# A change to a kernel

A Trainium2 kernel in Tile for eight cores. Each change is traced through the code before it is run; then its result is given, and at the end why.

## The inputs

From the reference program:

~~~python
kernel_name = 'mk_adaln_d1_jaxref_r4_c38039'
~~~

The reference program's inputs, by name, type and shape, before any split over the cores:

~~~text
L0_attn_x: bfloat16 [8, 1024, 256]
L0_attn_W_in: bfloat16 [768, 256]
L0_attn_W_out: bfloat16 [256, 256]
L0_ffn_routing_W: bfloat16 [8, 256]
L0_ffn_expert_bias: bfloat16 [8]
L0_ffn_sW1: bfloat16 [256, 128]
L0_ffn_sb1: bfloat16 [128]
L0_ffn_sW2: bfloat16 [128, 256]
L0_ffn_sb2: bfloat16 [256]
L0_ffn_rW1: bfloat16 [8, 256, 128]
L0_ffn_rb1: bfloat16 [8, 128]
L0_ffn_rW2: bfloat16 [8, 128, 256]
L0_ffn_rb2: bfloat16 [8, 256]
L0_c: bfloat16 [8, 256]
L0_wmod: bfloat16 [256, 1536]
~~~

## The kernel

This version passes the check below.

~~~python
import einops
import numpy as np
import concourse.tile as tile
from concourse import mybir
from concourse.kernels.custom_comms.operand import get_peer_info
from concourse.libnrt import PhysicalAddress
from concourse.replica_groups import logical_to_physical_core_id
F32 = mybir.dt.float32
BF = mybir.dt.bfloat16
F16 = mybir.dt.float16
A = mybir.AluOpType
AF = mybir.ActivationFunctionType
AX = mybir.AxisListType
ET = mybir.EngineType
CORES = ("core_a", "core_b", "hbm")
P = 128
def input_shard_spec():
    return {"L0_attn_x": (CORES, None, None), "L0_c": (CORES, None)}
def _root(arm):
    rank = arm.logical % 8
    root = logical_to_physical_core_id(arm.logical - rank, arm.node_id_4)
    return rank, get_peer_info(arm.pa, PhysicalAddress.from_phys(root % 128, node_id=arm.node_id_4))
def _kappa():
    j = np.arange(6, dtype=np.float32)
    alpha = (j + 1.0) ** (-1.5)
    tail = np.flip(np.cumsum(np.flip(alpha)))
    beta = np.concatenate([np.zeros(1, np.float32), tail[1:]])
    beta = (beta / beta.sum()).astype(np.float64)
    return [float(v) for v in (4 * beta[2], 4 * beta[4], beta[1], 16 * beta[3], beta[5])]
TABLES = {"s": "silu_and_others", "e": "natural_log_exp_and_others"}
class View:
    def __init__(self, lt, idx, chain):
        self.lt, self.idx, self.chain = lt, idx, chain
    def _n(self, f, c):
        return View(self.lt, f(self.idx), self.chain + [c])
    def __getitem__(self, k):
        return self._n(lambda a: a[k], lambda ap: ap[k])
    def rearrange(self, p, **kw):
        return self._n(lambda a: einops.rearrange(a, p, **kw), lambda ap: ap.rearrange(p, **kw))
    def unsqueeze(self, d):
        return self._n(lambda a: np.expand_dims(a, d), lambda ap: ap.unsqueeze(d))
    def to_broadcast(self, s):
        return self._n(lambda a: np.broadcast_to(a, s), lambda ap: ap.to_broadcast(s))
    @property
    def free(self):
        return int(np.prod(self.idx.shape[1:]))
    def span(self):
        i = self.idx
        return int(i.min()), int(i.max())
    def ap(self):
        r = self.lt.base
        for c in self.chain:
            r = c(r)
        return r
class LT:
    def __init__(self, tag, shape, dtype, name):
        self.tag, self.shape, self.dtype, self.name = tag, shape, dtype, name
        self.uses, self.log, self.base, self.slot = [], [], None, None
        n = int(np.prod(shape[1:]))
        self.n = n
        self.bank = 512 if dtype == F32 else 1024
        self.full = np.broadcast_to(np.arange(n, dtype=np.int32).reshape([1] + list(shape[1:])), shape)
    def __getitem__(self, k):
        return View(self, self.full, [])[k]
class Op:
    __slots__ = ("eng", "fn", "cost", "prio", "deps", "lts", "idx", "lat", "start", "end", "ndep", "succ", "tab", "name", "stage", "cols")
class Sched:
    LAT = 0.17
    def __init__(self):
        self.ops, self.tags, self.lts, self.base_prio, self.step = [], {}, [], 0.0, 0.0
        self.lt_psum = set()
    def tag(self, name, pool, bufs, n, dtype, psum=False):
        self.tags[name] = dict(pool=pool, bufs=bufs, n=n, dtype=dtype, psum=psum, tiles=[])
    def tile(self, tag, shape, dtype, name=None, pool=None):
        if tag not in self.tags:
            self.tag(tag, pool, 1, int(np.prod(shape[1:])), dtype)
        lt = LT(tag, list(shape), dtype, name or tag)
        self.lts.append(lt)
        return lt
    stage = None
    def at(self, prio, step=0.01, stage=None):
        self.stage = stage or prio
        self.base_prio, self.step = prio, step
    def add(self, eng, fn, cost, reads, writes, lat=None, name=None):
        o = Op()
        o.eng, o.fn, o.cost, o.lat = eng, fn, cost, self.LAT if lat is None else lat
        o.tab = None
        o.name, o.stage = name, self.stage
        o.prio = self.base_prio
        self.base_prio += self.step
        o.idx = len(self.ops)
        deps, lts = {}, []
        for v, w in [(v, False) for v in reads] + [(v, True) for v in writes]:
            lo, hi = v.span()
            for j, l2, h2, w2 in v.lt.log:
                if (w or w2) and lo <= h2 and l2 <= hi and j != o.idx:
                    deps[j] = deps.get(j, False) or w2
                elif w and w2 and eng == "PE" and self.ops[j].eng == "PE" and lo // v.lt.bank == l2 // v.lt.bank:
                    deps[j] = True
            if v.lt not in lts:
                lts.append(v.lt)
        for v, w in [(v, False) for v in reads] + [(v, True) for v in writes]:
            lo, hi = v.span()
            v.lt.log.append((o.idx, lo, hi, w))
        for t in lts:
            t.uses.append(o.idx)
        o.deps, o.lts = deps, lts
        self.ops.append(o)
        return o
    TICK = 3.413
    FILL = 1e9
    SWITCH = 0.5
    def count(self, t, cols):
        k = int(t / self.TICK)
        self.ticks[k] = self.ticks.get(k, 0) + cols
        self.cols.append((t, cols))
    def window(self, t):
        return sum(c for u, c in self.cols[-60:] if u > t - self.TICK)
    def pe_time(self, t, cols):
        warm = self.ticks.get(int(t / self.TICK) - 1, 0) >= 3060
        return cols / (1950.0 if warm else 1200.0)
    def schedule(self):
        self.ticks, self.cols, self.table = {}, [], None
        for o in self.ops:
            o.end = None
        ops = self.ops
        for o in ops:
            o.succ, o.ndep = [], len(o.deps)
        for o in ops:
            for j in o.deps:
                ops[j].succ.append(o.idx)
        remaining = {id(t): len(t.uses) for t in self.lts}
        slots = {n: [0.0] * t["bufs"] for n, t in self.tags.items()}
        efree, ready, order = {}, {}, []
        avail = {}
        for o in ops:
            if o.ndep == 0:
                avail[o.idx] = 0.0
        hold = {n: [None] * t["bufs"] for n, t in self.tags.items()}
        left = len(ops)
        queue = {n: [] for n in self.tags}
        for t in self.lts:
            if t.uses:
                queue[t.tag].append(t)
        for q in queue.values():
            q.sort(key=lambda t: ops[t.uses[0]].prio)
        def head(n):
            q = queue[n]
            while q[0].slot is not None:
                q.pop(0)
            return q[0]
        while left:
            best = None
            per = {}
            for i, rt in avail.items():
                o = ops[i]
                s = max(rt, efree.get(o.eng, 0.0))
                ok = True
                for t in o.lts:
                    if t.slot is None:
                        fr = [slots[t.tag][k] for k in range(len(slots[t.tag])) if hold[t.tag][k] is None]
                        if not fr or (len(fr) == 1 and head(t.tag) is not t):
                            ok = False
                            break
                        s = max(s, min(fr))
                if ok:
                    if o.tab and o.tab != self.table:
                        s = max(s, efree.get(o.eng, 0.0) + 1.3) + self.SWITCH
                    per.setdefault(o.eng, []).append((s, o.prio, i))
            if not per:
                raise RuntimeError("stuck: " + str([(ops[i].idx, [t.name for t in ops[i].lts]) for i in avail]))
            for e, l in per.items():
                m = min(x[0] for x in l)
                c = min((x for x in l if x[0] <= m + self.EPS), key=lambda x: (x[1], x[0]))
                if best is None or c[0] < best[0]:
                    best = c
            s, _, i = best
            o = ops[i]
            del avail[i]
            for t in o.lts:
                if t.slot is None:
                    k = min((k for k in range(len(slots[t.tag])) if hold[t.tag][k] is None), key=lambda k: slots[t.tag][k])
                    t.slot = k
                    hold[t.tag][k] = t
            if o.tab and o.tab != self.table:
                s -= self.SWITCH
            if o.eng == "PE":
                f = efree.get("PE", 0.0)
                if self.fill_from.end is not None and f < self.fill_from.end + 0.3:
                    f = max(f, self.fill_from.end + 0.3)
                while self.fill_from.end is not None and f + 0.2 < s and self.window(f) < self.FILL:
                    c = self.pe_time(f, 128)
                    self.count(f + c, 96)
                    order.append(None)
                    f += c
                    s = max(s, f)
                o.start = s
                o.end = s + max(self.pe_time(s, o.cost * 1e3), 0.04)
                self.count(o.end, o.cols)
            elif o.tab and o.tab != self.table:
                self.table = o.tab
                order.append(o.tab)
                o.start, o.end = s, s + o.cost
            else:
                o.start, o.end = s, s + o.cost
            efree[o.eng] = o.end
            order.append(o)
            left -= 1
            for t in o.lts:
                remaining[id(t)] -= 1
                if remaining[id(t)] == 0:
                    hold[t.tag][t.slot] = None
                    slots[t.tag][t.slot] = max(ops[u].end + ops[u].lat for u in t.uses)
            for j in o.succ:
                q = ops[j]
                q.ndep -= 1
                if q.ndep == 0:
                    r = 0.0
                    for d, raw in q.deps.items():
                        p = ops[d]
                        if p.eng == q.eng:
                            r = max(r, p.end + (0.0 if p.eng == "PE" else 0.13 if p.lat <= self.LAT else p.lat))
                        else:
                            r = max(r, p.end + p.lat)
                    avail[j] = r
        self.order = order
        self.span = max(o.end for o in order if isinstance(o, Op))
        self.nfill = sum(o is None for o in order)
        return self.span
    def emit(self):
        for n, t in self.tags.items():
            for k in range(t["bufs"]):
                t["tiles"].append(t["pool"].tile([P, t["n"]], t["dtype"], name=f"{n}_{k}"))
        for t in self.lts:
            if t.slot is None:
                continue
            g = self.tags[t.tag]
            b = g["tiles"][t.slot][:]
            if t.dtype != g["dtype"]:
                b = b.bitcast(t.dtype)
            b = b[0 : t.shape[0], 0 : t.n]
            if len(t.shape) > 2:
                names = "abcdef"[: len(t.shape) - 1]
                b = b.rearrange("p (" + " ".join(names) + ") -> p " + " ".join(names), **{c: s for c, s in zip(names, t.shape[1:])})
            t.base = b
        for o in self.order:
            if isinstance(o, str):
                self.load_table(TABLES[o])
            else:
                (o.fn if o else self.filler)()
class Eng:
    def __init__(self, sched, key, obj):
        self._s, self._k, self._o = sched, key, obj
    def __getattr__(self, m):
        def call(*args, **kw):
            views = [a for a in list(args) + list(kw.values()) if isinstance(a, View)]
            out = kw.get("out", args[0] if args else None)
            writes = [out] if isinstance(out, View) else []
            reads = [v for v in views if v is not out]
            cost, lat = _cost(self._k, m, args, kw, out, reads, self._s)
            obj = self._o
            def fn():
                a = [x.ap() if isinstance(x, View) else x for x in args]
                k = {n: (x.ap() if isinstance(x, View) else x) for n, x in kw.items()}
                getattr(obj, m)(*a, **k)
            o = self._s.add(self._k, fn, cost, reads, writes, lat, f"{m}:{out.lt.name if isinstance(out, View) else None}")
            if self._k == "PE":
                mv = args[2] if m == "matmul" else args[1]
                o.cols = (args[2].free if m == "matmul" else out.free) * (4 if mv.lt.dtype == F32 else 1)
            return o
        return call
def _cost(k, m, args, kw, out, reads, sch):
    ps = lambda v: isinstance(v, View) and sch.tags[v.lt.tag]["psum"]
    if m == "dma_start":
        v = out if isinstance(out, View) else reads[0]
        by = v.free * v.idx.shape[0] * (4 if v.lt.dtype == F32 else 2)
        return 0.1 + by / 330e3, 2.0
    n = out.free
    if k == "PE":
        mv = args[2] if m == "matmul" else args[1]
        f4 = mv.lt.dtype == F32
        cols = args[2].free if m == "matmul" else out.free
        c = max(cols, 64) / 1e3
        return (max(0.4, 4 * c) if f4 else c), 0.2
    n = max([n] + [v.free for v in reads if v.idx.shape[0] == out.idx.shape[0]]) if m in ("tensor_reduce", "bn_stats", "max") else n
    anyps = ps(out) or any(ps(v) for v in reads)
    allbf = all(v.lt.dtype in (BF, F16) for v in reads + [out])
    if k == "ACT":
        aps = sum(isinstance(kw.get(q), View) for q in ("scale", "bias"))
        return (0.83 * n + (50 if anyps else 93) + 93 * aps + 60) / 1e3, None
    if k == "DVE":
        if m == "reciprocal":
            r = 6.3
        elif m in ("scalar_tensor_tensor", "tensor_reduce", "bn_stats", "max", "bn_aggr"):
            r = 1.04
        elif anyps:
            r = 1.04
        elif m in ("tensor_tensor", "tensor_sub"):
            r = 0.52 if allbf else 1.04
        else:
            r = 0.26 if allbf else 0.52
        return (r * n + 70) / 1e3, None
    if kw.get("op") == A.pow:
        return 0.35 + 0.16 * n, None
    r = {"tensor_tensor": 2.07 if allbf else 2.24, "tensor_scalar": 3.5, "tensor_copy": 0.95, "memset": 0.95}.get(m, 2.2)
    return (r * n + 70) / 1e3, None
OFF = {'A1': -2.01, 'A2': 2.96, 'A3': 11.77, 'F1': 17.9, 'F2': 26.78, 'PER': 8.93, 'S0': -13.23, 'S1': -11.11, 'S2': 10.56, 'S3': 21.31}
def build(ins, outs, nc, consts, send):
    R = Sched()
    R.EPS = 0.05
    sb, ps = "sb", "ps"
    kap = _kappa()
    clip = float(np.float32(1.0 - 1e-6))
    V, S, G, T = (Eng(R, k, o) for k, o in (("DVE", nc.vector), ("ACT", nc.scalar), ("Pool", nc.gpsimd), ("PE", nc.tensor)))
    D = Eng(R, "SP", nc.sync)
    DA = Eng(R, "ACT", nc.scalar)
    for b in range(3):
        R.tag(f"C{b}", ps, 1, 512, F32, psum=True)
    R.tag("p", ps, 3, 512, F32, psum=True)
    R.tag("y", ps, 2, 512, F32, psum=True)
    def w(name, shape, dtype):
        return R.tile(name, shape, dtype, pool=sb)
    def psum(shape, dtype, name, tag="p"):
        return R.tile(tag, shape, dtype, name)
    def many(tag, bufs, shape, dtype):
        R.tag(tag, sb, bufs, int(np.prod(shape[1:])), dtype)
    x = w("x", [P, 8, 256], BF)
    ccol = w("ccol", [P, 2], BF)
    cst = w("cst", [P, 3, P], BF)
    wmod = w("wmod", [P, 2, 1536], BF)
    win = w("win", [P, 6, 256], BF)
    wout = w("wout", [P, 2, 256], BF)
    rwn = w("rwn", [8, 256], BF)
    ebr = w("ebr", [1, 8], BF)
    b1n = w("b1n", [9, P], BF)
    b2n = w("b2n", [9, 256], BF)
    w1 = w("w1", [P, 2, 9, P], BF)
    w2 = w("w2", [P, 9, 256], BF)
    xsrc = ins["L0_attn_x"][:, :, :].rearrange("a (j p) d -> p (a j) d", p=P)
    wms = ins["L0_wmod"][:, :].rearrange("(k p) e -> p k e", p=P)
    wis = ins["L0_attn_W_in"][:, :].rearrange("(t p) d -> p t d", p=P)
    R.at(OFF["S0"], stage="S0")
    D.dma_start(x[:, 0:2, :], xsrc[:, 0:2, :])
    DA.dma_start(ccol[:], ins["L0_c"][:, :].rearrange("a (k p) -> p (a k)", p=P))
    DA.dma_start(cst[:], consts[:, :].rearrange("p (m s) -> p m s", s=P))
    DA.dma_start(wmod[:, :, 0:512], wms[:, :, 0:512])
    D.dma_start(win[:, 0:4, :], wis[:, 0:4, :])
    D.dma_start(win[:, 4:6, :], wis[:, 4:6, :])
    D.dma_start(x[:, 2:4, :], xsrc[:, 2:4, :])
    D.dma_start(wmod[:, :, 512:1536], wms[:, :, 512:1536])
    D.dma_start(wout[:], ins["L0_attn_W_out"][:, :].rearrange("(t p) d -> p t d", p=P))
    D.dma_start(rwn[:], ins["L0_ffn_routing_W"][:, :])
    D.dma_start(ebr[:], ins["L0_ffn_expert_bias"][:].unsqueeze(0))
    D.dma_start(b1n[0:8, :], ins["L0_ffn_rb1"][:, :])
    D.dma_start(b1n[8:9, :], ins["L0_ffn_sb1"][:].unsqueeze(0))
    D.dma_start(b2n[0:8, :], ins["L0_ffn_rb2"][:, :])
    D.dma_start(b2n[8:9, :], ins["L0_ffn_sb2"][:].unsqueeze(0))
    for k in range(2):
        D.dma_start(w1[:, k, 0:8, :], ins["L0_ffn_rW1"][:, k * P : (k + 1) * P, :].rearrange("e p h -> p e h"))
    D.dma_start(w1[:, :, 8, :], ins["L0_ffn_sW1"][:, :].rearrange("(k p) h -> p k h", p=P))
    D.dma_start(w2[:, 0:8, :], ins["L0_ffn_rW2"][:, :, :].rearrange("e h d -> h e d"))
    D.dma_start(w2[:, 8, :], ins["L0_ffn_sW2"][:, :])
    D.dma_start(x[:, 4:8, :], xsrc[:, 4:8, :])
    idb = cst[:, 2, :]
    half = w("half", [P, 2], F32)
    V.memset(half[:, 0:1], -0.5)
    V.memset(half[:, 1:2], 0.5)
    bm1 = w("bm1", [P, 3], F32)
    for n, v in enumerate((-1.0, -2.5, -0.75)):
        V.memset(bm1[:, n : n + 1], v)
    brow = w("brow", [P, 768], F16)
    onesb = w("onesb", [P, P], F16)
    V.memset(brow[:], 0.0)
    V.memset(onesb[:], 0.0)
    V.memset(onesb[0:3, :], 1.0)
    V.memset(onesb[32:35, :], 1.0)
    SA = w("SA", [P, 10, 5, 32], F32)
    V.memset(SA[:, 0:2, :, :], 0.0)
    ones = w("ones", [P, P], F32)
    V.memset(ones[:], 1.0)
    KAP2 = w("KAP2", [P, 2, 5, 16], F32)
    for b in range(5):
        V.memset(KAP2[:, :, b, :], kap[b])
    onesq = ones
    I32 = w("I32", [P, P], F32)
    U32 = w("U32", [P, P], F32)
    L32 = w("L32", [P, P], F32)
    V.tensor_copy(I32[:], idb)
    def split3(dst, src, tmp):
        V.tensor_copy(dst[0], src)
        V.tensor_sub(tmp, src, dst[0])
        V.tensor_copy(dst[1], tmp)
        V.tensor_sub(tmp, tmp, dst[1])
        V.tensor_copy(dst[2], tmp)
    sc = w("sc", [P, 2], F32)
    sc3 = w("sc3", [P, 3, 2], BF)
    tmp2 = w("tmp2", [P, 2], F32)
    S.activation(sc[:], ccol[:], AF.Silu).tab = "s"
    split3([sc3[:, i, :] for i in range(3)], sc[:], tmp2[:])
    modc = w("modc", [P, 10], F32)
    ca1, cb1, sbc = modc[:, 2:4], modc[:, 8:10], modc[:, 6:8]
    def mods(m0, m1):
        mp = psum([P, 10, 3], F32, "mp")
        for m in range(m0, m1):
            for t in range(2):
                for k in range(2):
                    T.matmul(mp[:, 2 * m + t, :], wmod[:, k, m * 256 + t * P : m * 256 + t * P + P], sc3[:, :, k], start=(k == 0), stop=(k == 1))
        V.tensor_reduce(modc[:, 2 * m0 : 2 * m1], mp[:, 2 * m0 : 2 * m1, :], axis=AX.X, op=A.add)
    mods(0, 2)
    V.tensor_scalar(ca1, ca1, 1.0, None, op0=A.add)
    WT = w("WT", [P, 2, 768], BF)
    for k in range(2):
        wtp = psum([P, 512], BF, "wtp")
        for t in range(4):
            T.transpose(wtp[:, t * P : (t + 1) * P], win[:, t, k * P : (k + 1) * P], idb)
        S.activation(WT[:, k, 0:512], wtp[:], AF.Copy, scale=0.25)
    wvp = psum([P, 2, 2, P], BF, "wvp")
    for k in range(2):
        for t in range(2):
            T.transpose(wvp[:, k, t, :], win[:, 4 + t, k * P : (k + 1) * P], idb)
    S.copy(WT[:, :, 512:768], wvp[:].rearrange("p k t q -> p k (t q)"))
    sa3 = w("sa3", [P, 3, 2], BF)
    split3([sa3[:, i, :] for i in range(3)], modc[:, 0:2], tmp2[:])
    for n0, n1 in ((0, 512), (512, 768)):
        brp = psum([3, 512], F32, "brp")
        for k in range(2):
            T.matmul(brp[:, 0 : n1 - n0], sa3[:, :, k], WT[:, k, n0:n1], start=(k == 0), stop=(k == 1))
        S.copy(brow[0:3, n0:n1], brp[:, 0 : n1 - n0])
        V.tensor_tensor(brow[32:35, n0:n1], brp[:, 0 : n1 - n0], brow[0:3, n0:n1], op=A.subtract)
    zz = w("zz", [P, P], BF)
    V.memset(zz[:], 0.0)
    fill_ready = R.ops[-1]
    CB = [R.tile(f"C{b}", [P, 512], F32) for b in range(3)]
    T.matmul(CB[2][:, 416:512], zz[:], zz[:, 0:96], start=True, stop=True, skip_group_check=True)
    fill_ready = R.ops[-1]
    R.at(OFF["S1"], stage="S1")
    V.tensor_copy(U32[:], cst[:, 0, :])
    V.tensor_copy(L32[:], cst[:, 1, :])
    C16 = w("C16", [P, 5, 2, P], F16)
    for b in range(5):
        V.tensor_scalar(C16[:, b, :, :], cst[:, 0:2, :], kap[b], None, op0=A.mult)
    R.at(OFF["S2"], stage="S2")
    mods(2, 5)
    V.tensor_scalar(cb1, cb1, 1.0, None, op0=A.add)
    def gate(dst, src, n, wd):
        a, s = w(f"ga_{n}", [P, wd], F32), w(f"gs_{n}", [P, wd], F32)
        S.activation(a[:], src, AF.Abs)
        V.tensor_scalar(a[:], a[:], 0.25, None, op0=A.max)
        V.tensor_scalar(s[:], src, 0.0, 2.0, op0=A.is_ge, op1=A.mult)
        V.scalar_tensor_tensor(dst, s[:], -1.0, a[:], op0=A.add, op1=A.mult)
    gac = w("gac", [P, 2], F32)
    gate(gac[:], modc[:, 4:6], "a", 2)
    WoG = w("WoG", [P, 2, 256], BF)
    WoT = w("WoT", [P, 2, 256], BF)
    for t in range(2):
        V.tensor_scalar(WoG[:, t, :], wout[:, t, :], gac[:, t : t + 1], None, op0=A.mult)
    wop = psum([P, 2, 256], BF, "wop")
    for c in range(2):
        for t in range(2):
            T.transpose(wop[:, c, t * P : (t + 1) * P], WoG[:, t, c * P : (c + 1) * P], idb)
    S.copy(WoT[:], wop[:])
    rwT = w("rwT", [P, 2, 8], F32)
    rwc = w("rwc", [P, 2, 8], F32)
    rwp = psum([P, 2, 8], BF, "rwp")
    for k in range(2):
        T.transpose(rwp[:, k, :], rwn[:, k * P : (k + 1) * P], idb[0:8, 0:8])
    V.tensor_copy(rwT[:], rwp[:])
    for k in range(2):
        V.tensor_scalar(rwc[:, k, :], rwT[:, k, :], cb1[:, k : k + 1], None, op0=A.mult)
    mnp = psum([P, 8], F32, "mnp")
    for k in range(2):
        T.matmul(mnp[:], ones[:], rwc[:, k, :], start=(k == 0), stop=(k == 1))
    for k in range(2):
        V.scalar_tensor_tensor(rwc[:, k, :], mnp[:], -1.0 / 256, rwc[:, k, :], op0=A.mult, op1=A.add)
    tmp16 = w("tmp16", [P, 2, 8], F32)
    R1 = w("R1", [P, 2, 2, 8], BF)
    R2 = w("R2", [P, 2, 2, 8], BF)
    def split2(dst, src):
        V.tensor_copy(dst[:, :, 0, :], src)
        V.tensor_tensor(tmp16[:], src, dst[:, :, 0, :], op=A.subtract)
        V.tensor_copy(dst[:, :, 1, :], tmp16[:])
    split2(R1, rwc[:])
    WoF = w("WoF", [P, 2, 256], F32)
    V.tensor_copy(WoF[:], WoG[:])
    r2p = psum([P, 2, 8], F32, "r2p")
    for c in range(2):
        for t in range(2):
            T.matmul(r2p[:, c, :], WoF[:, t, c * P : (c + 1) * P], rwc[:, t, :], start=(t == 0), stop=(t == 1))
    r2s = w("r2s", [P, 2, 8], F32)
    V.tensor_copy(r2s[:], r2p[:])
    split2(R2, r2s[:])
    sbb = w("sbb", [P, 2, P], F32)
    for k in range(2):
        V.tensor_scalar(sbb[:, k, :], ones[:], sbc[:, k : k + 1], None, op0=A.mult)
    eb32 = w("eb32", [1, 8], F32)
    V.tensor_copy(eb32[:], ebr[:])
    c8p = psum([P, 8], F32, "c8p")
    for k in range(2):
        T.matmul(c8p[:], sbb[:, k, :], rwT[:, k, :], start=(k == 0), stop=False)
    T.matmul(c8p[:], ones[0:1, :], eb32[:], start=False, stop=True)
    cst8 = w("cst8", [P, 8], F32)
    V.tensor_copy(cst8[:], c8p[:])
    R.at(OFF["S3"], stage="S3")
    scb = w("scb", [P, 3, 2, P], BF)
    for i in range(3):
        for k in range(2):
            V.tensor_scalar(scb[:, i, k, :], ones[:], sc3[:, i, k : k + 1], None, op0=A.mult)
    gp = psum([P, 256], F32, "gp")
    for i in range(3):
        for k in range(2):
            T.matmul(gp[:], scb[:, i, k, :], wmod[:, k, 1280:1536], start=(i + k == 0), stop=(i + k == 3))
    gbr = w("gbr", [P, 256], F32)
    gbb = w("gbb", [P, 256], F32)
    S.copy(gbr[:], gp[:])
    gate(gbb[:], gbr[:], "b", 256)
    b1p = psum([P, 16], BF, "b1p")
    b1 = w("b1", [P, 9], F32)
    T.transpose(b1p[:, 0:9], b1n[:], idb[0:9, 0:9])
    V.tensor_copy(b1[:], b1p[:, 0:9])
    b2g = w("b2g", [P, 256], BF)
    V.memset(b2g[:], 0.0)
    V.tensor_tensor(b2g[0:9, :], b2n[:], gbb[0:9, :], op=A.mult)
    sel = w("sel", [P, 8, P], BF)
    for e in range(8):
        V.tensor_copy(sel[:, e, :], cst[:, 2, e : e + 1].to_broadcast([P, P]))
    w2g = w("w2g", [P, 9, 256], BF)
    for e in (8, 0, 1, 2, 3, 4, 5, 6, 7):
        G.tensor_tensor(w2g[:, e, :], w2[:, e, :], gbb[:], op=A.mult)
    xT = w("xT", [P, 2, 1024], BF)
    oT = w("oT", [P, 2, 1024], BF)
    Cs = [CB[b // 2][:, (b % 2) * 256 : (b % 2) * 256 + 256] for b in range(5)]
    Cd = CB[2][:, 256:416]
    many("st", 2, [P, 2, 6], F32)
    many("mv", 2, [P, 2, 2], F32)
    many("rr", 2, [P, 2], F32)
    many("hn", 2, [P, 512], F32)
    many("hi", 2, [P, 512], F16)
    many("lo", 2, [P, 512], F16)
    many("B", 2, [P, 5120], F32)
    many("Z", 1, [P, 1024], F32)
    many("um", 1, [P, 1024], F32)
    many("vb", 2, [P, 512], BF)
    many("Pv", 3, [P, 2560], BF)
    many("H", 3, [P, 512], F32)
    many("Sq", 2, [P, 160], F32)
    many("Qp", 2, [P, 2560], BF)
    many("dn", 2, [P, 160], F32)
    many("rd", 2, [P, 32], F32)
    many("o", 2, [P, 512], BF)
    many("r2", 2, [P, 2], F32)
    many("nm2", 2, [P, 2], F32)
    many("h2", 2, [P, 512], BF)
    many("h2T", 2, [P, 512], BF)
    many("sm", 6, [P, 16], F32)
    many("mx", 2, [P, 16], F32)
    cfxs = [w(f"cfx{n}", [P, 2, P], BF) for n in range(2)]
    for q in cfxs:
        V.memset(q[:], 0.0)
        V.memset(q[:, :, 8:9], 1.0)
    many("cfT", 2, [P, 256], BF)
    many("hd", 5, [P, 512], BF)
    many("mine", 2, [P, 512], BF)
    st8 = {}
    def stats(src, st, mv, t):
        V.bn_stats(st[:, t, :], src)
        V.bn_aggr(mv[:, t, :], st[:, t, :])
    def rsqrt(dst_, var, n):
        V.tensor_scalar(dst_, var, 1e-5, None, op0=A.add)
        G.tensor_tensor(dst_, dst_, half[:, 0:1].to_broadcast([P, n]), op=A.pow)
    fl = dict(skip_group_check=True)
    def A1(i):
        d = st8.setdefault(i, {})
        st = R.tile("st", [P, 2, 6], F32)
        mv = R.tile("mv", [P, 2, 2], F32)
        rr = R.tile("rr", [P, 2], F32)
        hn = R.tile("hn", [P, 2, 256], F32)
        hi = R.tile("hi", [P, 2, 256], F16)
        lo = R.tile("lo", [P, 2, 256], F16)
        for t in range(2):
            stats(x[:, 2 * i + t, :], st, mv, t)
        rsqrt(rr[:], mv[:, :, 1], 2)
        for t in range(2):
            V.tensor_scalar(hn[:, t, :], x[:, 2 * i + t, :], mv[:, t, 0:1], rr[:, t : t + 1], op0=A.subtract, op1=A.mult)
        hT = psum([P, 2, 256], F32, "hT")
        for t in range(2):
            for k in range(2):
                T.transpose(hT[:, k, t * P : (t + 1) * P], hn[:, t, k * P : (k + 1) * P], I32[:])
        for k in range(2):
            S.activation(hi[:, k, :], hT[:, k, :], AF.Copy, scale=ca1[:, k : k + 1])
            V.scalar_tensor_tensor(lo[:, k, :], hT[:, k, :], ca1[:, k : k + 1], hi[:, k, :], op0=A.mult, op1=A.subtract)
        d.update(hi=hi, lo=lo)
    def A2(i):
        d = st8[i]
        hi, lo = d["hi"], d["lo"]
        B = R.tile("B", [P, 5, 2, 512], F32)
        Z = R.tile("Z", [P, 2, 512], F32)
        um = R.tile("um", [P, 2, 512], F32)
        vb = R.tile("vb", [P, 2, 256], BF)
        for t in range(2):
            ts = slice(t * P, (t + 1) * P)
            qk = psum([P, 512], F32, "qk")
            T.matmul(qk[:], onesb[:], brow[:, 0:512], start=True, stop=False)
            for k in range(2):
                T.matmul(qk[:], hi[:, k, ts], WT[:, k, 0:512], start=False, stop=False)
                T.matmul(qk[:], lo[:, k, ts], WT[:, k, 0:512], start=False, stop=(k == 1))
            V.tensor_scalar(B[:, 2, t, :], qk[:], clip, -clip, op0=A.min, op1=A.max)
            S.activation(B[:, 0, t, :], B[:, 2, t, :], AF.Square)
        vp = psum([P, 2, 256], F32, "vp")
        for t in range(2):
            ts = slice(t * P, (t + 1) * P)
            T.matmul(vp[:, t, :], onesb[:], brow[:, 512:768], start=True, stop=False)
            for k in range(2):
                T.matmul(vp[:, t, :], hi[:, k, ts], WT[:, k, 512:768], start=False, stop=(k == 1))
        S.copy(vb[:], vp[:])
        S.activation(um[:], B[:, 0, :, :], AF.Identity, bias=bm1[:, 2:3])
        S.activation(Z[:], B[:, 0, :, :], AF.Square, scale=4.0, bias=bm1[:, 1:2])
        S.activation(B[:, 1, :, :], B[:, 0, :, :], AF.Square, scale=2.0, bias=bm1[:, 0:1])
        G.tensor_tensor(B[:, 3, :, :], um[:], B[:, 2, :, :], op=A.mult)
        V.scalar_tensor_tensor(B[:, 4, :, :], Z[:], -1.25, B[:, 2, :, :], op0=A.add, op1=A.mult)
        Pv = R.tile("Pv", [P, 5, 2, 256], BF)
        sl = slice(2 + 2 * i, 4 + 2 * i)
        for b in (2, 0, 1, 3, 4):
            if b < 2:
                V.scalar_tensor_tensor(Pv[:, b, :, :], B[:, b, :, 256:512], -0.5, vb[:], op0=A.add, op1=A.mult)
            else:
                G.tensor_tensor(Pv[:, b, :, :], B[:, b, :, 256:512], vb[:], op=A.mult)
            H = R.tile("H", [P, 64, 8], F32)
            B4 = B[:, b, :, :].rearrange("p t (h d) -> p (t h) d", d=16)
            G.tensor_tensor(H[:], B4[:, :, 0:8], B4[:, :, 8:16], op=A.add)
            V.tensor_reduce(SA[:, sl, b, :], H[:].rearrange("p (t h) d -> p t h d", t=2), axis=AX.X, op=A.add)
            if b < 2:
                V.tensor_scalar(SA[:, sl, b, :], SA[:, sl, b, :], -8.0, None, op0=A.add)
        Sq = R.tile("Sq", [P, 2, 5, 16], F32)
        G.tensor_tensor(Sq[:], SA[:, sl, :, 0:16], KAP2[:], op=A.mult)
        d.update(B=B, Pv=Pv, Sq=Sq)
    def XT(i):
        xp = psum([P, 2, 256], BF, "xTp")
        for k in range(2):
            for t in range(2):
                T.transpose(xp[:, k, t * P : (t + 1) * P], x[:, 2 * i + t, k * P : (k + 1) * P], idb)
        S.copy(xT[:, :, i * 256 : i * 256 + 256], xp[:])
    def A3(i):
        d = st8[i]
        B, Pv, Sq = d["B"], d["Pv"], d["Sq"]
        Qp = R.tile("Qp", [P, 2, 5, 256], BF)
        Sks = lambda a: SA[:, a : a + 2, :, 16:32]
        for t in range(2):
            j = 2 * i + t
            prev = (lambda b: Pv[:, b, 0, :]) if t else (lambda b: st8[i - 1]["Pv"][:, b, 1, :])
            for b in range(5):
                if j:
                    T.matmul(Cs[b], C16[:, b, 1, :], prev(b), start=False, stop=False, **fl)
                T.matmul(Cs[b], C16[:, b, 0, :], Pv[:, b, t, :], start=(j == 0 and b % 2 == 0), stop=True, **fl)
            V.scalar_tensor_tensor(Qp[:, t, 0:2, :], B[:, 0:2, t, 0:256], -0.5, CB[0][:].rearrange("p (b d) -> p b d", b=2), op0=A.add, op1=A.mult)
            V.tensor_tensor(Qp[:, t, 2:4, :], B[:, 2:4, t, 0:256], CB[1][:].rearrange("p (b d) -> p b d", b=2), op=A.mult)
            V.tensor_tensor(Qp[:, t, 4, :], B[:, 4, t, 0:256], Cs[4], op=A.mult)
        if i:
            T.matmul(Cd, L32[:], Sks(2 * i), start=False, stop=False, **fl)
        T.matmul(Cd, onesq[:], Sks(2 * i + 1), start=False, stop=False, **fl)
        T.matmul(Cd, U32[:], Sks(2 * i + 2), start=False, stop=True, **fl)
        dn = R.tile("dn", [P, 2, 5, 16], F32)
        V.tensor_tensor(dn[:], Sq[:], Cd.rearrange("p (t b h) -> p t b h", t=2, h=16), op=A.mult)
        rd = R.tile("rd", [P, 2, 16], F32)
        V.tensor_reduce(rd[:], dn[:].rearrange("p t b h -> p t h b"), axis=AX.X, op=A.add)
        V.tensor_scalar(rd[:], rd[:], 1e-7, None, op0=A.add)
        V.reciprocal(rd[:], rd[:])
        npm = psum([P, 2, 256], F32, "npm")
        for t in range(2):
            for b in range(5):
                T.matmul(npm[:, t, :], idb, Qp[:, t, b, :], start=(b == 0), stop=(b == 4))
        o = R.tile("o", [P, 2, 256], BF)
        V.tensor_tensor(o[:].rearrange("p t (h d) -> p (t h) d", d=16), npm[:].rearrange("p t (h d) -> p (t h) d", d=16), rd[:].rearrange("p t h -> p (t h)").unsqueeze(2).to_broadcast([P, 32, 16]), op=A.mult)
        op = psum([P, 2, 256], BF, "op")
        for c in range(2):
            for t in range(2):
                T.transpose(op[:, c, t * P : (t + 1) * P], o[:, t, c * P : (c + 1) * P], idb)
        S.copy(oT[:, :, i * 256 : i * 256 + 256], op[:])
    def F1(i):
        d = st8[i]
        y = psum([P, 2, 256], F32, "y", tag="y")
        T.matmul(y[:].rearrange("p t d -> p (t d)"), idb, x[:, 2 * i : 2 * i + 2, :].rearrange("p t d -> p (t d)"), start=True, stop=False, **fl)
        for t in range(2):
            gs = slice((2 * i + t) * P, (2 * i + t + 1) * P)
            for c in range(2):
                T.matmul(y[:, t, :], oT[:, c, gs], WoT[:, c, :], start=False, stop=(c == 1), **fl)
        st2 = R.tile("st", [P, 2, 6], F32)
        mv2 = R.tile("mv", [P, 2, 2], F32)
        r2 = R.tile("r2", [P, 2], F32)
        nm2 = R.tile("nm2", [P, 2], F32)
        h2 = R.tile("h2", [P, 2, 256], BF)
        h2T = R.tile("h2T", [P, 2, 256], BF)
        lg = R.tile("sm", [P, 2, 8], F32, "lg")
        ab = R.tile("sm", [P, 2, 8], F32, "ab")
        cf = R.tile("sm", [P, 2, 8], F32, "cf")
        mx = R.tile("mx", [P, 2, 8], F32, "mx")
        cfx = cfxs[i % 2]
        for t in range(2):
            stats(y[:, t, :], st2, mv2, t)
        rsqrt(r2[:], mv2[:, :, 1], 2)
        V.scalar_tensor_tensor(nm2[:], mv2[:, :, 0], -1.0, r2[:], op0=A.mult, op1=A.mult)
        for t in range(2):
            S.activation(h2[:, t, :], y[:, t, :], AF.Identity, scale=r2[:, t : t + 1], bias=nm2[:, t : t + 1])
        lgp = psum([P, 2, 8], F32, "lgp")
        for t in range(2):
            gs = slice((2 * i + t) * P, (2 * i + t + 1) * P)
            n = 0
            for m, Rr in ((xT, R1), (oT, R2)):
                for k in range(2):
                    for s in range(2):
                        T.matmul(lgp[:, t, :], m[:, k, gs], Rr[:, k, s, :], start=(n == 0), stop=(n == 7))
                        n += 1
        for t in range(2):
            V.scalar_tensor_tensor(lg[:, t, :], lgp[:, t, :], r2[:, t : t + 1], cst8[:], op0=A.mult, op1=A.add)
        def softplus_tail():
            a, l = ab[:].ap(), lg[:].ap()
            nc.scalar.activation(a, l, AF.Abs)
            nc.scalar.activation(a, a, AF.Exp, scale=-1.0)
            nc.scalar.activation(a, a, AF.Ln, bias=1.0)
        R.add("ACT", softplus_tail, 0.5, [lg[:]], [ab[:]]).tab = "e"
        V.scalar_tensor_tensor(cf[:], lg[:], 1e-35, ab[:], op0=A.max, op1=A.add)
        def sqrt_tail():
            c = cf[:].ap()
            nc.scalar.activation(c, c, AF.Ln)
            nc.scalar.activation(c, c, AF.Exp, scale=0.5)
        R.add("ACT", sqrt_tail, 0.35, [cf[:]], [cf[:]]).tab = "e"
        for t in range(2):
            V.max(mx[:, t, :], lg[:, t, :])
            V.scalar_tensor_tensor(cfx[:, t, 0:8], lg[:, t, :], mx[:, t, 1:2], cf[:, t, :], op0=A.is_ge, op1=A.mult)
        hq = psum([P, 2, 256], BF, "hq")
        for k in range(2):
            for t in range(2):
                T.transpose(hq[:, k, t * P : (t + 1) * P], h2[:, t, k * P : (k + 1) * P], idb)
        for k in range(2):
            S.activation(h2T[:, k, :], hq[:, k, :], AF.Identity, scale=cb1[:, k : k + 1], bias=sbc[:, k : k + 1])
        cfT = R.tile("cfT", [P, 256], BF)
        ctp = psum([P, 256], BF, "ctp")
        for t in range(2):
            T.transpose(ctp[:, t * P : (t + 1) * P], cfx[:, t, :], idb)
        V.tensor_copy(cfT[:], ctp[:])
        d.update(h2T=h2T, cfT=cfT, y=y)
    def F2(i):
        d = st8[i]
        h2T, cfT, y = d["h2T"], d["cfT"], d["y"]
        for e0 in (8, 0, 2, 4, 6):
            es = [8] if e0 == 8 else [e0, e0 + 1]
            hpp = psum([P, 2, 256], F32, "hpp")
            hd = R.tile("hd", [P, 2, 256], BF)
            for n, e in enumerate(es):
                for k in range(2):
                    T.matmul(hpp[:, n, :], w1[:, k, e, :], h2T[:, k, :], start=(k == 0), stop=(k == 1))
            for n, e in enumerate(es):
                S.activation(hd[:, n, :], hpp[:, n, :], AF.Silu, bias=b1[:, e : e + 1]).tab = "s"
            if e0 < 8:
                cbp = psum([P, 2, 256], F32, "cbp")
                for n, e in enumerate(es):
                    T.matmul(cbp[:, n, :], sel[:, e, :], cfT[:], start=True, stop=True)
                V.tensor_tensor(hd[:], hd[:], cbp[:], op=A.mult)
            for n, e in enumerate(es):
                for t in range(2):
                    T.matmul(y[:, t, :], hd[:, n, t * P : (t + 1) * P], w2g[:, e, :], start=False, stop=(e == 7), **fl)
            if e0 == 8:
                for t in range(2):
                    T.matmul(y[:, t, :], cfT[:, t * P : (t + 1) * P], b2g[:], start=False, stop=False, **fl)
        mine = R.tile("mine", [P, 2, 256], BF)
        S.copy(mine[:], y[:])
        R.add("Pool", lambda: send(i, mine[:].ap()), 0.5, [mine[:]], [])
    def filler():
        nc.tensor.matmul(CB[2][:, 416:512].ap(), zz[:].ap(), zz[:, 0:96].ap(), start=False, stop=True, skip_group_check=True)
    R.load_table = nc.scalar.preload_act_table_set
    R.filler, R.fill_from = filler, fill_ready
    for i in range(4):
        b = i * OFF["PER"]
        R.at(b + OFF["A1"], stage=f"A1{i}")
        A1(i)
        R.at(b + OFF["A2"], stage=f"A2{i}")
        A2(i)
        XT(i)
        R.at(b + OFF["A3"], stage=f"A3{i}")
        A3(i)
        R.at(b + OFF["F1"], stage=f"F1{i}")
        F1(i)
        R.at(b + OFF["F2"], stage=f"F2{i}")
        F2(i)
    return R
def kernel(tc: tile.TileContext, ins: dict, outs: list) -> None:
    nc = tc.nc
    upper = np.triu(np.ones((P, P)))
    c = np.concatenate([upper, 1.0 - upper, np.eye(P)], axis=1)
    consts = nc.inline_tensor(c.astype(mybir.dt.np(BF)), name="tri")
    dst = outs[0][:, :, :].rearrange("r (j p) d -> p r j d", p=P)
    with tc.sbuf_pool(name="sb", bufs=1) as sb, tc.psum_pool(name="ps", bufs=1) as ps:
        every = sb.tile([P, 7, 8, 256], BF, name="every")
        with tc.collective(replica_groups=[list(range(8))], shared_outs=[every[:]], sems=4) as cc:
            first = [True]
            def send(i, mine):
                js = (2 * i, 2 * i + 1)
                for arm in tc.SwitchCoreId([ET.Pool, ET.SP], n=256):
                    rank, pi = _root(arm)
                    if rank:
                        cc.remote_dma(every[:, rank - 1, js[0] : js[1] + 1, :], mine, remote_sem=cc.sems[i], pid=pi.peer_pid, routing_id=pi.peer_routing_id, dma_engine_mask=pi.peer_dma_mask)
                    else:
                        if first[0]:
                            cc.wait_entry_barrier(synchronizes=[])
                        nc.sync.dma_start(out=dst[:, 0, js[0] : js[1] + 1, :], in_=mine)
                        cc.wait_inc(cc.sems[i], 3 * 16 + 4 * 8, acquire=[every[:, :, js[0] : js[1] + 1, :]])
                        for j in js:
                            nc.sync.dma_start(out=dst[:, 1:8, j, :], in_=every[:, :, j, :])
                first[0] = False
            R = build(ins, outs, nc, consts, send)
            for t in R.tags.values():
                t["pool"] = ps if t["psum"] else sb
            R.schedule()
            with tc.manual_schedule():
                R.emit()
~~~

## The check

Each version is built for the chip and then run in the instruction-level simulator with its race detector on. The run must end, and the outputs must be finite and agree with the reference within bounds. A version can fail by a data race, a semaphore race, a deadlock, NaN or inf, wrong values, a read of memory that it has not written, or a refusal by the build. The simulator fills memory that was never written with NaN and refuses most reads of bytes that still belong to an earlier tile. Tile gives a tile its slot at its first write; tiles of one tag take their slots in the order in which the code first writes them, while other ready work may be reordered; a deadlock over slots is found when the kernel is built.

## Change 1, to the kernel above

~~~diff
--- before.py
+++ after.py
@@ -143,7 +143,7 @@
             if t.uses:
                 queue[t.tag].append(t)
         for q in queue.values():
-            q.sort(key=lambda t: ops[t.uses[0]].prio)
+            q.sort(key=lambda t: (ops[t.uses[0]].prio, t.uses[0]))
         def head(n):
             q = queue[n]
             while q[0].slot is not None:
@@ -169,9 +169,12 @@
                     per.setdefault(o.eng, []).append((s, o.prio, i))
             if not per:
                 raise RuntimeError("stuck: " + str([(ops[i].idx, [t.name for t in ops[i].lts]) for i in avail]))
-            for e, l in per.items():
+            for e in ("SP", "ACT", "DVE", "Pool", "PE"):
+                l = per.get(e)
+                if not l:
+                    continue
                 m = min(x[0] for x in l)
-                c = min((x for x in l if x[0] <= m + self.EPS), key=lambda x: (x[1], x[0]))
+                c = min((x for x in l if x[0] <= m + self.EPS), key=lambda x: (x[1], x[2]))
                 if best is None or c[0] < best[0]:
                     best = c
             s, _, i = best
@@ -304,7 +307,8 @@
         return 0.35 + 0.16 * n, None
     r = {"tensor_tensor": 2.07 if allbf else 2.24, "tensor_scalar": 3.5, "tensor_copy": 0.95, "memset": 0.95}.get(m, 2.2)
     return (r * n + 70) / 1e3, None
-OFF = {'A1': -2.01, 'A2': 2.96, 'A3': 11.77, 'F1': 17.9, 'F2': 26.78, 'PER': 8.93, 'S0': -13.23, 'S1': -11.11, 'S2': 10.56, 'S3': 21.31}
+OFF = {"PER": 16.83, "S0": -162.71, "S1": -73.42, "S2": -61.49, "S3": -5.09, "A10": -351.1, "A11": -184.15, "A12": -94.87, "A13": -93.61, "A20": -46.88, "A21": -22.49, "A22": 0.45, "A23": 25.49, "A30": -67.51, "A31": 52.99, "A32": 60.95, "A33": 99.25, "F10": -1.77, "F11": 58.84, "F12": 109.15, "F13": 99.64, "F20": -23.42, "F21": 79.8, "F22": 60.09, "F23": 100.05}
+MODE = {"Pv": "DAGGG", "Sm": "HDHDH", "hn": "D"}
 def build(ins, outs, nc, consts, send):
     R = Sched()
     R.EPS = 0.05
@@ -365,22 +369,22 @@
     half = w("half", [P, 2], F32)
     V.memset(half[:, 0:1], -0.5)
     V.memset(half[:, 1:2], 0.5)
-    bm1 = w("bm1", [P, 3], F32)
-    for n, v in enumerate((-1.0, -2.5, -0.75)):
+    bm1 = w("bm1", [P, 4], F32)
+    for n, v in enumerate((-1.0, -2.5, -0.75, -0.5)):
         V.memset(bm1[:, n : n + 1], v)
     brow = w("brow", [P, 768], F16)
     onesb = w("onesb", [P, P], F16)
-    V.memset(brow[:], 0.0)
-    V.memset(onesb[:], 0.0)
-    V.memset(onesb[0:3, :], 1.0)
-    V.memset(onesb[32:35, :], 1.0)
+    G.memset(onesb[:], 0.0)
+    G.memset(onesb[0:3, :], 1.0)
+    G.memset(onesb[32:35, :], 1.0)
+    G.memset(brow[:], 0.0)
     SA = w("SA", [P, 10, 5, 32], F32)
-    V.memset(SA[:, 0:2, :, :], 0.0)
+    G.memset(SA[:, 0:2, :, :], 0.0)
     ones = w("ones", [P, P], F32)
     V.memset(ones[:], 1.0)
     KAP2 = w("KAP2", [P, 2, 5, 16], F32)
     for b in range(5):
-        V.memset(KAP2[:, :, b, :], kap[b])
+        G.memset(KAP2[:, :, b, :], kap[b])
     onesq = ones
     I32 = w("I32", [P, P], F32)
     U32 = w("U32", [P, P], F32)
@@ -434,11 +438,11 @@
     T.matmul(CB[2][:, 416:512], zz[:], zz[:, 0:96], start=True, stop=True, skip_group_check=True)
     fill_ready = R.ops[-1]
     R.at(OFF["S1"], stage="S1")
-    V.tensor_copy(U32[:], cst[:, 0, :])
-    V.tensor_copy(L32[:], cst[:, 1, :])
+    G.tensor_copy(U32[:], cst[:, 0, :])
+    G.tensor_copy(L32[:], cst[:, 1, :])
     C16 = w("C16", [P, 5, 2, P], F16)
     for b in range(5):
-        V.tensor_scalar(C16[:, b, :, :], cst[:, 0:2, :], kap[b], None, op0=A.mult)
+        S.activation(C16[:, b, :, :], cst[:, 0:2, :], AF.Copy, scale=kap[b])
     R.at(OFF["S2"], stage="S2")
     mods(2, 5)
     V.tensor_scalar(cb1, cb1, 1.0, None, op0=A.add)
@@ -501,10 +505,12 @@
     cst8 = w("cst8", [P, 8], F32)
     V.tensor_copy(cst8[:], c8p[:])
     R.at(OFF["S3"], stage="S3")
+    scf = w("scf", [P, 3, 2], F32)
+    V.tensor_copy(scf[:], sc3[:])
     scb = w("scb", [P, 3, 2, P], BF)
     for i in range(3):
         for k in range(2):
-            V.tensor_scalar(scb[:, i, k, :], ones[:], sc3[:, i, k : k + 1], None, op0=A.mult)
+            S.activation(scb[:, i, k, :], ones[:], AF.Copy, scale=scf[:, i, k : k + 1])
     gp = psum([P, 256], F32, "gp")
     for i in range(3):
         for k in range(2):
@@ -518,11 +524,11 @@
     T.transpose(b1p[:, 0:9], b1n[:], idb[0:9, 0:9])
     V.tensor_copy(b1[:], b1p[:, 0:9])
     b2g = w("b2g", [P, 256], BF)
-    V.memset(b2g[:], 0.0)
+    G.memset(b2g[:], 0.0)
     V.tensor_tensor(b2g[0:9, :], b2n[:], gbb[0:9, :], op=A.mult)
     sel = w("sel", [P, 8, P], BF)
     for e in range(8):
-        V.tensor_copy(sel[:, e, :], cst[:, 2, e : e + 1].to_broadcast([P, P]))
+        G.tensor_copy(sel[:, e, :], cst[:, 2, e : e + 1].to_broadcast([P, P]))
     w2g = w("w2g", [P, 9, 256], BF)
     for e in (8, 0, 1, 2, 3, 4, 5, 6, 7):
         G.tensor_tensor(w2g[:, e, :], w2[:, e, :], gbb[:], op=A.mult)
@@ -533,6 +539,8 @@
     many("st", 2, [P, 2, 6], F32)
     many("mv", 2, [P, 2, 2], F32)
     many("rr", 2, [P, 2], F32)
+    many("nm", 2, [P, 2], F32)
+    many("Kb", 2, [P, 512], BF)
     many("hn", 2, [P, 512], F32)
     many("hi", 2, [P, 512], F16)
     many("lo", 2, [P, 512], F16)
@@ -555,8 +563,8 @@
     many("mx", 2, [P, 16], F32)
     cfxs = [w(f"cfx{n}", [P, 2, P], BF) for n in range(2)]
     for q in cfxs:
-        V.memset(q[:], 0.0)
-        V.memset(q[:, :, 8:9], 1.0)
+        G.memset(q[:], 0.0)
+        G.memset(q[:, :, 8:9], 1.0)
     many("cfT", 2, [P, 256], BF)
     many("hd", 5, [P, 512], BF)
     many("mine", 2, [P, 512], BF)
@@ -579,8 +587,14 @@
         for t in range(2):
             stats(x[:, 2 * i + t, :], st, mv, t)
         rsqrt(rr[:], mv[:, :, 1], 2)
-        for t in range(2):
-            V.tensor_scalar(hn[:, t, :], x[:, 2 * i + t, :], mv[:, t, 0:1], rr[:, t : t + 1], op0=A.subtract, op1=A.mult)
+        if MODE["hn"] == "A":
+            nm = R.tile("nm", [P, 2], F32)
+            V.scalar_tensor_tensor(nm[:], mv[:, :, 0], -1.0, rr[:], op0=A.mult, op1=A.mult)
+        for t in range(2):
+            if MODE["hn"] == "A":
+                S.activation(hn[:, t, :], x[:, 2 * i + t, :], AF.Identity, scale=rr[:, t : t + 1], bias=nm[:, t : t + 1])
+            else:
+                V.tensor_scalar(hn[:, t, :], x[:, 2 * i + t, :], mv[:, t, 0:1], rr[:, t : t + 1], op0=A.subtract, op1=A.mult)
         hT = psum([P, 2, 256], F32, "hT")
         for t in range(2):
             for k in range(2):
@@ -620,14 +634,24 @@
         Pv = R.tile("Pv", [P, 5, 2, 256], BF)
         sl = slice(2 + 2 * i, 4 + 2 * i)
         for b in (2, 0, 1, 3, 4):
-            if b < 2:
+            if MODE["Pv"][b] == "A":
+                Kb = R.tile("Kb", [P, 2, 256], BF)
+                if b < 2:
+                    S.activation(Kb[:], B[:, b, :, 256:512], AF.Identity, bias=bm1[:, 3:4])
+                else:
+                    S.copy(Kb[:], B[:, b, :, 256:512])
+                V.tensor_tensor(Pv[:, b, :, :], Kb[:], vb[:], op=A.mult)
+            elif b < 2:
                 V.scalar_tensor_tensor(Pv[:, b, :, :], B[:, b, :, 256:512], -0.5, vb[:], op0=A.add, op1=A.mult)
             else:
-                G.tensor_tensor(Pv[:, b, :, :], B[:, b, :, 256:512], vb[:], op=A.mult)
-            H = R.tile("H", [P, 64, 8], F32)
+                (G if MODE["Pv"][b] == "G" else V).tensor_tensor(Pv[:, b, :, :], B[:, b, :, 256:512], vb[:], op=A.mult)
             B4 = B[:, b, :, :].rearrange("p t (h d) -> p (t h) d", d=16)
-            G.tensor_tensor(H[:], B4[:, :, 0:8], B4[:, :, 8:16], op=A.add)
-            V.tensor_reduce(SA[:, sl, b, :], H[:].rearrange("p (t h) d -> p t h d", t=2), axis=AX.X, op=A.add)
+            if MODE["Sm"][b] == "H":
+                H = R.tile("H", [P, 64, 8], F32)
+                G.tensor_tensor(H[:], B4[:, :, 0:8], B4[:, :, 8:16], op=A.add)
+                V.tensor_reduce(SA[:, sl, b, :], H[:].rearrange("p (t h) d -> p t h d", t=2), axis=AX.X, op=A.add)
+            else:
+                V.tensor_reduce(SA[:, sl, b, :], B[:, b, :, :].rearrange("p t (h d) -> p t h d", d=16), axis=AX.X, op=A.add)
             if b < 2:
                 V.tensor_scalar(SA[:, sl, b, :], SA[:, sl, b, :], -8.0, None, op0=A.add)
         Sq = R.tile("Sq", [P, 2, 5, 16], F32)
@@ -736,7 +760,7 @@
         ctp = psum([P, 256], BF, "ctp")
         for t in range(2):
             T.transpose(ctp[:, t * P : (t + 1) * P], cfx[:, t, :], idb)
-        V.tensor_copy(cfT[:], ctp[:])
+        S.copy(cfT[:], ctp[:])
         d.update(h2T=h2T, cfT=cfT, y=y)
     def F2(i):
         d = st8[i]
@@ -755,31 +779,35 @@
                 for n, e in enumerate(es):
                     T.matmul(cbp[:, n, :], sel[:, e, :], cfT[:], start=True, stop=True)
                 V.tensor_tensor(hd[:], hd[:], cbp[:], op=A.mult)
-            for n, e in enumerate(es):
-                for t in range(2):
+            for n, e, t in [(n, e, t) for n, e in enumerate(es) for t in range(2)] if e0 != 6 or i < 3 else [(0, 6, 0), (1, 7, 0), (0, 6, 1), (1, 7, 1)]:
                     T.matmul(y[:, t, :], hd[:, n, t * P : (t + 1) * P], w2g[:, e, :], start=False, stop=(e == 7), **fl)
             if e0 == 8:
                 for t in range(2):
                     T.matmul(y[:, t, :], cfT[:, t * P : (t + 1) * P], b2g[:], start=False, stop=False, **fl)
         mine = R.tile("mine", [P, 2, 256], BF)
-        S.copy(mine[:], y[:])
-        R.add("Pool", lambda: send(i, mine[:].ap()), 0.5, [mine[:]], [])
+        if i < 3:
+            S.copy(mine[:], y[:])
+            R.add("Pool", lambda: send(2 * i, 2, mine[:].ap()), 0.5, [mine[:]], [])
+        else:
+            for t in range(2):
+                S.copy(mine[:, t, :], y[:, t, :])
+                R.add("Pool", lambda t=t: send(2 * i + t, 1, mine[:, t : t + 1, :].ap()), 0.5, [mine[:, t : t + 1, :]], [])
     def filler():
         nc.tensor.matmul(CB[2][:, 416:512].ap(), zz[:].ap(), zz[:, 0:96].ap(), start=False, stop=True, skip_group_check=True)
     R.load_table = nc.scalar.preload_act_table_set
     R.filler, R.fill_from = filler, fill_ready
     for i in range(4):
         b = i * OFF["PER"]
-        R.at(b + OFF["A1"], stage=f"A1{i}")
+        R.at(b + OFF[f"A1{i}"], stage=f"A1{i}")
         A1(i)
-        R.at(b + OFF["A2"], stage=f"A2{i}")
+        R.at(b + OFF[f"A2{i}"], stage=f"A2{i}")
         A2(i)
         XT(i)
-        R.at(b + OFF["A3"], stage=f"A3{i}")
+        R.at(b + OFF[f"A3{i}"], stage=f"A3{i}")
         A3(i)
-        R.at(b + OFF["F1"], stage=f"F1{i}")
+        R.at(b + OFF[f"F1{i}"], stage=f"F1{i}")
         F1(i)
-        R.at(b + OFF["F2"], stage=f"F2{i}")
+        R.at(b + OFF[f"F2{i}"], stage=f"F2{i}")
         F2(i)
     return R
 def kernel(tc: tile.TileContext, ins: dict, outs: list) -> None:
@@ -790,22 +818,22 @@
     dst = outs[0][:, :, :].rearrange("r (j p) d -> p r j d", p=P)
     with tc.sbuf_pool(name="sb", bufs=1) as sb, tc.psum_pool(name="ps", bufs=1) as ps:
         every = sb.tile([P, 7, 8, 256], BF, name="every")
-        with tc.collective(replica_groups=[list(range(8))], shared_outs=[every[:]], sems=4) as cc:
-            first = [True]
-            def send(i, mine):
-                js = (2 * i, 2 * i + 1)
+        with tc.collective(replica_groups=[list(range(8))], shared_outs=[every[:]], sems=5) as cc:
+            first = [0]
+            def send(j0, n, mine):
+                c = first[0]
+                first[0] += 1
                 for arm in tc.SwitchCoreId([ET.Pool, ET.SP], n=256):
                     rank, pi = _root(arm)
                     if rank:
-                        cc.remote_dma(every[:, rank - 1, js[0] : js[1] + 1, :], mine, remote_sem=cc.sems[i], pid=pi.peer_pid, routing_id=pi.peer_routing_id, dma_engine_mask=pi.peer_dma_mask)
+                        cc.remote_dma(every[:, rank - 1, j0 : j0 + n, :], mine, remote_sem=cc.sems[c], pid=pi.peer_pid, routing_id=pi.peer_routing_id, dma_engine_mask=pi.peer_dma_mask)
                     else:
-                        if first[0]:
+                        if c == 0:
                             cc.wait_entry_barrier(synchronizes=[])
-                        nc.sync.dma_start(out=dst[:, 0, js[0] : js[1] + 1, :], in_=mine)
-                        cc.wait_inc(cc.sems[i], 3 * 16 + 4 * 8, acquire=[every[:, :, js[0] : js[1] + 1, :]])
-                        for j in js:
+                        nc.sync.dma_start(out=dst[:, 0, j0 : j0 + n, :], in_=mine)
+                        cc.wait_inc(cc.sems[c], 3 * 16 + 4 * 8, acquire=[every[:, :, j0 : j0 + n, :]])
+                        for j in range(j0, j0 + n):
                             nc.sync.dma_start(out=dst[:, 1:8, j, :], in_=every[:, :, j, :])
-                first[0] = False
             R = build(ins, outs, nc, consts, send)
             for t in R.tags.values():
                 t["pool"] = ps if t["psum"] else sb
~~~

### Trace

1. Hunks in order.
- The queue sort and the pick gain index tie-breaks, and engines are walked in a fixed list.
- `OFF` becomes one offset per stage and index. `MODE` is new.
- `bm1` grows to 4 columns.
- Memsets of `onesb`, `brow`, `SA`, `KAP2`, `b2g`, `cfx` and copies to `U32`, `L32`, `sel` go to Pool.
- `C16` and `scb` go to ACT, with a new `scf`. Tags `nm` and `Kb` are new.
- `Pv[1]` goes through `Kb`. Sums for b=1,3 reduce `B` directly. The `cfT` copy goes to ACT.
- The last expert pair of i=3 is reordered by t. `mine` of i=3 is copied and sent in halves. Five semaphores replace four, indexed by a send counter.

2. Engine walk. The keys given to `Eng` and `R.add` are DVE, ACT, Pool, PE and SP, and the tuple lists all five. A non-empty `per` therefore always gives a `best`. Ties now go to `x[2]`, the op index, which is the third element of `(s, o.prio, i)`. Closed.

3. New priorities: can an op be emitted before its producer? Dependencies come from `v.lt.log` in the order of `add` calls, and an op enters `avail` only when `q.ndep == 0`. Priority chooses among ready ops only. A10 at -351.1 still waits for `I32`, `x` and `ca1`. PE writes in one bank also chain through `lo // v.lt.bank == l2 // v.lt.bank`, so the `start` matmul stays first. A slot passes on only when `remaining` is 0, so all uses of the old tile are emitted first.

4. Can the slot search get stuck? Effective priorities: A12 is -94.87+33.66=-61.21, A13 is -93.61+50.49=-43.12, A20 is -46.88, A30 is -67.51, and S2 is -61.49. The `p` tag has 3 slots. A30's `npm` sorts ahead of A20's `qk`, yet `npm` needs `Qp`, which needs A20. When one slot is left it is kept for `head`, so a `qk` needs two free.

Could `hT` of A12 and of A13 hold two slots while `hi` (2 buffers, held by A10 and A11) waits for A20? That would raise "stuck". It needs both `hT` tiles to be taken before A20's matmuls finish with `hi` of A10. `x[:, 4:8, :]` is the last load on SP, after about 3 MB (`wmod` 786 KB, `w1` and `w2` 590 KB each), so it ends near 10 us plus latency. A20 waits only for `WT`, `brow` and `hi`, from the early loads. The picker takes the earliest start, so A20's first `qk` probably comes before A13's `hT`. This is not certain by hand, but the schedule is deterministic. The risk stays open and small.

5. Pool moves. All operands are SBUF: `cst`, `U32`, `L32`, `sel`, `onesb`, `brow`, `SA`, `KAP2`, `b2g`, `cfx`. None is PSUM, which the Trainium skill's PSUM page forbids to GpSimd. `onesb` is written whole and then in rows 0:3 and 32:35. The spans overlap, so the order holds, and each partition stays with one core. `brow` is zeroed before `S.copy(brow[0:3...` by a logged write-write dependency. `half` and `bm1` stay on DVE.

6. ACT moves. `AF.Copy` with a float scale is what `WT` uses, and with a `[P,1]` fp32 scale what `hi` uses. `scf` is fp32, written by `V.tensor_copy(scf[:], sc3[:])` before `scb` reads it. `sc3` values are exact in fp32, so `scb` keeps its values. `C16` gets kap times 0 or 1 rounded to fp16, as before. `S.copy(cfT[:], ctp[:])` reads PSUM on ACT, which is legal.

7. `Kb`. `MODE["Pv"]` is D, A, G, G, G. For b=1, `Kb` is B[1]-0.5 with `bm1[:, 3:4]`, filled by the fourth memset (-0.5). The shape [P,2,256] matches 512 elements. The product `Kb*vb` equals the old (B-0.5)*vb with one more bf16 rounding of about 2^-9, next to the bf16 rounding of `Pv` itself. The value is sound.

8. Direct sums. For b=1 and 3, `B[:, b, :, :]` viewed as "p t h d" is [P,2,32,16], reduced over d to [P,2,32], which is the shape of `SA[:, sl, b, :]`. The old path added halves 0:8 and 8:16 and then reduced 8, so the sum is the same. For b=1 the -8.0 correction (16 times 0.5) still follows. `H` is made only in the H branch, where it is written before it is read.

9. `nm` is never used while `MODE["hn"]` is "D". Its two pool tiles are named in `emit` and neither written nor read. Its queue is empty and `head("nm")` is never called.

10. Space, in bytes per partition. Large tiles: `B` 40960, `every` 28672, `Pv` 15360, `Qp` 10240, then `xT` and `oT`, `hn`/`hi`/`lo`, and `Z`/`um` 8192 each, and the rest, in all 206208. Small tiles padded to 32 bytes add about 2080, giving 208288. New: `Kb` 2048, `nm` 64, `scf` 32, giving 210432. The SBUF page leaves about 208 KiB, which is 212992. About 2.5 KiB remains, so it fits.

11. Last pair of i=3. The order is (6,t0),(7,t0),(6,t1),(7,t1), each with `start=False`, so every term is added once per half. `S.copy(mine[:, 0, :], y[:, 0, :])` reads half of a bank while PE may write the other half. The scheduler draws no edge there, so is it a bank collision? Tile serializes a same-bank pair of two engines in one tensor, in emission order. The copy either waits for the matmuls emitted before it, or later ones wait for it. `bn_stats` of `y[:, 0, :]` in F1 has the same shape of access. No bits are cleared, so the sums stand.

12. Sends. i=0..2 give three sends of two rows; i=3 gives two sends of one row: `send(6, 1, ..)` and `send(7, 1, ..)`. The counter c runs 0..4 against `sems=5`. F22 is at 93.75 and F21 at 96.63, so the order of i may swap, but c and j0 are used together in both arms of one call and every core emits one program. Each semaphore is used once, with target 3*16+4*8=80. The seven remote DMAs still have 128 partitions outermost, and the same masks apply. The barrier falls at c==0, the first emitted. `lambda t=t` binds its half, and `i` belongs to the `F2` call. Rows 0..7 are each covered once.

13. Weighing. No certain fault was found. The riskiest new access is the half-bank read of `y` in i=3, closed by Tile's bank-level dependency. The remaining doubts are the slot search with A30 ahead of A20 and the 2.5 KiB margin. The forecast is a pass.

Verdict before the run: it passes the check (chance of passing: 80 in 100).

### Result

The version passed the check.

## Why change 1 passed

A near version read memory that it had not written, or went out of bounds:

~~~text
concourse.bass_interp.WorkerFailure: Worker process crashed during simulation: 2 (exit code 1), 3 (exit code 1), 4 (exit code 1), 5 (exit code 1), 6 (exit code 1), 7 (exit code 1)
Worker 2 raised RuntimeError: Attempt to read data for sbuf tensor hd_0_229 (id: 118) accessed memory that's uninitialized
(The other workers' errors are in this exception's `raised`, and on stderr.)
~~~

From that version to this one (the hunks that bear on the fault; 3 others are left out):

~~~diff
--- before.py
+++ after.py
@@ -780,5 +780,5 @@
                     T.matmul(cbp[:, n, :], sel[:, e, :], cfT[:], start=True, stop=True)
                 V.tensor_tensor(hd[:], hd[:], cbp[:], op=A.mult)
-            for n, e, t in [(n, e, t) for n, e in enumerate(es) for t in range(2)] if e0 < 6 or i < 3 else [(0, 6, 0), (1, 7, 0), (0, 6, 1), (1, 7, 1)]:
+            for n, e, t in [(n, e, t) for n, e in enumerate(es) for t in range(2)] if e0 != 6 or i < 3 else [(0, 6, 0), (1, 7, 0), (0, 6, 1), (1, 7, 1)]:
                     T.matmul(y[:, t, :], hd[:, n, t * P : (t + 1) * P], w2g[:, e, :], start=False, stop=(e == 7), **fl)
             if e0 == 8:
~~~

The change could most easily break in the output matmuls of `F2`, where a special order is meant only for the last expert pair of i=3. The guard `if e0 != 6 or i < 3` keeps it there. At e0=8, i=3 it is true, so the comprehension gives (0,8,0) and (0,8,1): only half n=0 of `hd`, which the Silu for `es = [8]` wrote.

The near version's guard was `e0 < 6 or i < 3`. At e0=8, i=3 both parts are false, so the list meant for experts 6 and 7 ran. It read `hd[:, 1, ...]`, which that pass never writes, and used `w2g[:, 6]` and `w2g[:, 7]` in place of expert 8. The refused tensor is `hd_0_229`, slot 0 of tag `hd`. Likely slot 0 had held only the one-expert tile before: there are five tiles per i and five slots. The message names the tensor, not the instruction. The message supplies what decides here: this read of unwritten bytes of `hd` is refused.

The three other hunks that differ are not printed; the printed line alone decides whether `hd[:, 1]` is read at e0=8, i=3.

The trace in hindsight. The forecast was right, but no step decided it on the guard. Step 11 ran the list for 6 and 7 and never evaluated the condition at e0=8, i=3.

Step 5 is false: "each partition stays with one core". Pool cores are counted from the operand's start, so `onesb[32:35]` is written by core 2 in the whole memset and by core 0 in the `32:35` memset. The order needs a semaphore wait; whether Tile emits one is not printed, and on a chip it is not run.

Step 4 is false: "A20 waits only for WT, brow and hi". Its first matmul also reads `onesb`. The step also puts all 786 KB of `wmod` on SP: columns 0:512 are loaded by `DA` on ACT, so SP carries 524 KB of it, and about 2.5 MB, not 3 MB, go before `x[:, 4:8, :]`. Its slot argument was partly a guess; the pass settles it, and the margin of step 10.

To carry over. When a loop gains a special order for one trip under a condition, evaluate the condition for every value of the loop, including one out of numeric order such as 8 first, and check that the tile halves it selects were written on that trip.
